# A change to a kernel

A Trainium2 kernel in raw Bass. Each change is traced through the code before it is run; then its result is given, and at the end why.

## The inputs

The reference program's inputs, by name, type and shape:

~~~text
x: float32 [8, 256, 256]
ctx_2048: float32 [8, 77, 512]
mask_BxS2_ik0: int32 [8, 77]
mask_BxS2_if0: int32 [8, 77]
L0_xattn_b: float32 [1]
L0_ffn_gate_w: float32 [256, 8]
L0_ffn_Wg: float32 [8, 256, 704]
L0_ffn_Wu: float32 [8, 256, 704]
L0_ffn_Wd: float32 [8, 704, 256]
L0_ffn_Sg: float32 [256, 352]
L0_ffn_Su: float32 [256, 352]
L0_ffn_Sd: float32 [352, 256]
L1_xattn_W_in: float32 [256, 256]
L1_xattn_b_in: float32 [256]
L1_xattn_g_res: float32 [256]
L1_xattn_g_init: float32 [512]
L1_ffn_gate_w: float32 [32, 256]
L1_ffn_e_bias: float32 [32]
L1_ffn_up_w: float32 [32, 128, 256]
L1_ffn_down_w: float32 [32, 256, 128]
L1_ffn_shared_up_w: float32 [512, 256]
L1_ffn_shared_down_w: float32 [256, 512]
~~~

## The kernel

This version passes the check below. Parts that the changes do not touch are left out, as marked.

~~~python
from contextlib import ExitStack
import numpy as np
import concourse.bass as bass
from concourse import mybir
F32 = mybir.dt.float32
BF16 = mybir.dt.bfloat16
I32 = mybir.dt.int32
U32 = mybir.dt.uint32
ALU = mybir.AluOpType
ACT = mybir.ActivationFunctionType
AX = mybir.AxisListType
P = 128
B, S, D = 8, 256, 256
NT = B * S // P
NG = NT // 4
GB = (0, 4, 8, 12, NT)
NR = len(GB) - 1
# ... lines 18 to 26 left out
TOPK = 6
RW = 300
RW0, TRASH0 = D + 4, NBLK * P + P
RK, RC, RT6 = D, D + 8, D + 40
NB1 = (B * S * TOPK + E1 * (P - 1)) // P
# ... lines 32 to 52 left out
def shape_constants():
# ... lines 54 to 75 left out
    c[:, CT6:CT6 + NT] = (np.arange(NT)[None, :] * P + np.arange(P)[:, None]) * TOPK + TRASH
# ... lines 77 to 106 left out
class Lane:
    def __init__(self, e, signals):
        self.e, self.s, self.dry = e, signals, isinstance(e, Dry)
        self.count, self.met, self.order, self.copy, self.last = {}, {}, {}, None, None
# ... lines 111 to 122 left out
    def land(self, name, *key):
        return self.up(name, key, 16)
    def wait_ge(self, name, *key):
        if any(isinstance(k, int) and k < 0 for k in key):
            return
        value = self.s.at.get((self.copy, name, key), self.s.at.get((None, name, key)))
        if value is None:
            if not self.dry:
                raise KeyError((self.copy, name, key))
            return
        home = SHARED.get(name, name)
        if self.met.get(home, 0) < value:
            self.met[home] = value
            self.e.wait_ge(self.s.sem(home), value)
    def copies(self, number, limits, body):
        count, met, order, ends = dict(self.count), dict(self.met), dict(self.order), []
# ... lines 139 to 152 left out
        self.met = {k: min(m.get(k, 0) for _, m in ends) for k in ends[0][1]}
# ... lines 154 to 175 left out
UNITS = [(c, g) for g in range(NR) for c in range(SC)]
GROUP = {i: g for g in range(NR) for i in range(GB[g], GB[g + 1])}
# ... lines 178 to 194 left out
READY = tuple(8 * g + 15 for g in range(NR - 1))
# ... lines 196 to 200 left out
for g_ in range(NR - 1):
# ... lines 202 to 242 left out
def build(nc, x, ctxt, vb, mask, plT, b0, gate0, w0, w0s, winT, b_in, g_res, g_init, gate1, e_bias, w1, consts, out):
# ... lines 244 to 248 left out
    DY1 = nc.dram_tensor("rows_out", (TRASH + B * S * TOPK, D), F32).ap()
    yd = DY[TRASH0:TRASH0 + B * S * 2, :].rearrange("(t p k) d -> t p k d", p=P, k=2)
    y6d = DY1[TRASH:TRASH + B * S * TOPK, :].rearrange("(t p k) d -> t p (k d)", p=P, k=TOPK)
    cxd = ctxt.rearrange("b k d -> k b d")
    with ExitStack() as st:
# ... lines 254 to 287 left out
        MEM = sb("MEM", [P, 38624])
# ... lines 289 to 292 left out
        ROOM = MEM[:, 23808:36904]
        CX = ROOM[0:KV, 0:4096].rearrange("k (b d) -> k b d", b=B)
        A = ROOM[:, 4096:8320]
        XNA = ROOM[:, 8320:12480].rearrange("p (t d) -> p t d", t=NT)
# ... lines 297 to 355 left out
        XR = MEM[:, 27904:27904 + NT * RW].rearrange("p (t c) -> p t c", t=NT)
# ... lines 357 to 401 left out
        def pe_program(q):
# ... lines 403 to 471 left out
            def router_turn(i, n):
# ... lines 473 to 476 left out
                for c in range(2):
                    t = e.transpose(PB[:, k, 256 + c * P:256 + (c + 1) * P], XNA[:, i, c * P:(c + 1) * P], ident)
# ... lines 479 to 510 left out
            def turn_x(n, nb):
                kind, i = item(n, nb)
                src = XS[:, i % 3, :] if kind == "b" else XNA[:, i, :] if i < EARLY else XLATE[:, i % 2, :]
# ... lines 514 to 576 left out
            def mid(g, name, b6, b7):
                a = GB[g]
# ... lines 579 to 605 left out
                if name == "t2":
                    q.wait_ge("q2", g)
                    for h, b in ((0, b6), (1, b7)):
                        idle(b)
                        for i in (a + 2 * h, a + 2 * h + 1):
                            for c in range(2):
                                t = e.transpose(PB[:, b, (2 * (i % 2) + c) * P:(2 * (i % 2) + c + 1) * P],
                                                XR[:, i, c * P:(c + 1) * P], ident)
# ... lines 614 to 669 left out
            def up1(n):
                c, g = UNITS[n]
                lo, hi = GB[g] * P, GB[g + 1] * P
# ... lines 673 to 680 left out
            def down1(n):
                c, g = UNITS[n]
                a, m = GB[g], GB[g + 1] - GB[g]
# ... lines 684 to 715 left out
            def up2(s):
# ... lines 717 to 720 left out
                q.wait_ge("drn", NR - 1)
# ... lines 722 to 747 left out
            def end1(c):
# ... lines 749 to 751 left out
                for i in range(8, NT, 2):
# ... lines 753 to 758 left out
                    for k in range(TOPK):
                        e.matmul(o, ident, Y6[place(i)][:, k * D:(k + 1) * D], start=(k == 0), stop=False)
                    q.wait_ge("drn", NR - 1)
                    e.matmul(o, ident, X[:, i, :], start=False, stop=True).then_inc(*q.mark("sum", i))
            q.copies(number1, [2 * n for n in PAIRS], end1)
        def act_program(q):
            e = q.e
            e.dma_start(CX[:, 0:2, :], cxd[:, 0:2, :]).then_inc(*q.land("in_ctx0"))
            e.dma_start(MI, mask.rearrange("b k -> (b k)").partition_broadcast(P)).then_inc(*q.land("in_mask"))
            e.dma_start(PLI, plT).then_inc(*q.land("in_pl"))
            e.dma_start(GI, g_init[0:D].partition_broadcast(KV)).then_inc(*q.land("in_gi"))
            e.dma_start(CX[:, 2:B, :], cxd[:, 2:B, :]).then_inc(*q.land("in_ctx1"))
# ... lines 771 to 800 left out
            def router_rows(i):
                q.wait_ge("norm2", i // 4)
                e.activation(XNA[:, i, 0:D], X[:, i, :], ACT.Identity, bias=BX[:, i:i + 1],
# ... lines 804 to 845 left out
            def mid(g, name, b6=2, b7=3):
                a = GB[g]
                if name in ("q1", "q2"):
                    to = XQ if name == "q1" else XR[:, a:a + 4, 0:D]
# ... lines 850 to 897 left out
            def up1(n):
                c, g = UNITS[n]
                w = (GB[g + 1] - GB[g]) * P
# ... lines 901 to 919 left out
            def step(s, n_pairs):
                if 0 <= s - 2 < n_pairs:
# ... lines 922 to 924 left out
                    q.wait_ge("gy", NR - 1)
                    for b in (2 * r, 2 * r + 1):
                        q.wait_ge(f"yb{b % 16}", b - 16)
# ... lines 928 to 942 left out
            def end1(c):
# ... lines 944 to 946 left out
                for i in range(8, NT, 2):
# ... lines 948 to 951 left out
                    e.dma_start(od[:, i:i + 2, :], X[:, i:i + 2, :]).then_inc(*q.land("out_b", i))
            q.copies(number1, [2 * n for n in PAIRS], end1)
        def dve_program(q):
# ... lines 955 to 1184 left out
            e.reciprocal(XNA[:, :, D + 2], PR[:, 0, :]).then_inc(*q.mark("l0_v"))
            q.wait_ge(*q.last)
            e.scalar_tensor_tensor(XNA[:, :, D + 3], PR[:, 1, :], -1.0, XNA[:, :, D + 2], ALU.add, ALU.mult).then_inc(
# ... lines 1188 to 1247 left out
            e.tensor_copy(XNA[:, :, D], SF[:, 0, :])
            e.tensor_copy(XNA[:, :, D + 1], CC[:, CT0:CT0 + NT])
# ... lines 1250 to 1334 left out
            def norm2(g, name, scale, shift, *off):
                a, b = GB[g], GB[g + 1]
# ... lines 1337 to 1340 left out
            def mid(g, name, b6=2, b7=3):
                a, b = GB[g], GB[g + 1]
# ... lines 1343 to 1386 left out
            def route_init():
# ... lines 1388 to 1407 left out
                e.memset(XR[:, :, RT6:RW], 0.0).then_inc(*q.mark("mid_v"))
                q.wait_ge(*q.last)
                e.tensor_copy(XR[:, :, RT6], CC[:, CT6:CT6 + NT]).then_inc(*q.mark("mid_v"))
# ... lines 1411 to 1413 left out
            def picks(g):
# ... lines 1415 to 1450 left out
                top(scb, rep, TOPK)
                q.wait_ge(*q.last)
                e.tensor_tensor(smb, s32, rep[:, :, 0:32], ALU.is_gt).then_inc(*q.mark("smb", g))
            def shares(g):
                a, b = GB[g], GB[g + 1]
# ... lines 1456 to 1465 left out
                e.scalar_tensor_tensor(XR[:, a:b, RC:RC + 32], cmb, 2.5, bc(den, 32), ALU.mult, ALU.mult)
            def slots(g, b7):
                a, b = GB[g], GB[g + 1]
# ... lines 1469 to 1504 left out
                for i in range(a, b):
                    t = e.max(XR[:, i, RK:RK + 8], tt[:, i - a, :])
                t.then_inc(*q.mark("mid_v"))
                q.wait_ge(*q.last)
                e.tensor_copy(SLOT1[:, a:b, :], XR[:, a:b, RK:RK + 8]).then_inc(*q.mark("slot1", g))
# ... lines 1510 to 1543 left out
            def behind_blocks(g, name, *banks):
                mid(g, name, *banks)
                if name == "left":
                    pages_left(g)
                    if g == NR - 1:
# ... lines 1549 to 1551 left out
            def number_pages():
                q.wait_ge("base", NR - 1)
# ... lines 1554 to 1566 left out
            def down1(n):
                c, g = UNITS[n]
                a, m = GB[g], GB[g + 1] - GB[g]
# ... lines 1570 to 1603 left out
                e.tensor_tensor(PT6[:, m, :], xb[:, :, RT6], POS[:, a:a + 4], ALU.max).then_inc(*q.mark("l1_v"))
                q.wait_ge(*q.last)
                e.tensor_tensor(DST[:, a:a + 4], PT6[:, m, :], KK[:, m, :], ALU.add)
                e.tensor_reduce(WT[:, a:a + 4], OH[:, m, :, :], AX.X, ALU.add).then_inc(*q.mark("mq", k))
            def weights2(s):
                q.wait_ge("bu", s - 4)
                for j in range(2):
                    t = e.tensor_copy(WUP[s % 4][:, j, :], W1E[:, bass.ds(expert(packed, 2 * s + j), 1), 0:256].rearrange(
                        "p e c -> p (e c)"))
                t.then_inc(*q.mark("bw", s))
            def sum_rows(i):
                y = Y6[place(i)]
                q.wait_ge(f"l6_{place(i)}", i)
                e.tensor_tensor(y[:, 0:3 * D], y[:, 0:3 * D], y[:, 3 * D:6 * D], ALU.add).then_inc(*q.mark("l1_v"))
                q.wait_ge(*q.last)
                e.tensor_tensor(y[:, 0:D], y[:, 0:D], y[:, D:2 * D], ALU.add).then_inc(*q.mark("l1_v"))
                t = q.last
                yield
                q.wait_ge(*t)
                e.tensor_tensor(y[:, 0:D], y[:, 0:D], y[:, 2 * D:3 * D], ALU.add).then_inc(*q.mark("l1_v"))
                q.wait_ge(*q.last)
                q.wait_ge("drn", GROUP[i])
                e.tensor_tensor(X[:, i, :], X[:, i, :], y[:, 0:D], ALU.add).then_inc(*q.mark("sv", i))
                yield
            running = [None]
            def step(s, n_pairs):
                if s < 0:
                    q.wait_ge("tabe")
                    for j in range(4):
                        q.wait_ge(f"w1{j}", 8 * j + 7)
                for k in range(0 if s < 0 else s + 3, min(s + 4, n_pairs)):
                    if k % 2 == 0:
                        packed[k // 2] = four_experts(q, k // 2)
                    weights2(k)
                if s + 1 < n_pairs and (s + 1) % 2 == 0:
                    meta1((s + 1) // 2)
                if 0 <= s < n_pairs:
                    ht = HT1[:, s % 3, :, :].rearrange("p b c -> p (b c)")
                    q.wait_ge("brl", s)
                    e.tensor_tensor(ht, ht, PB[:, 4 + s % 4, 0:256], ALU.mult).then_inc(*q.mark("bh", s))
                if s in SUM6:
                    running[0] = sum_rows(SUM6[s])
                    next(running[0])
                if s - 2 in SUM6:
                    whole(running[0])
                if s in (54, 56):
                    whole(sum_rows(s // 2 - 21))
            for s in range(-1, COMMON):
                step(s, 58)
            def end1(c):
                n_pairs = PAIRS[c]
                for s in range(COMMON, n_pairs + 2):
                    step(s, n_pairs)
                for i in range(9, NT, 2):
                    whole(sum_rows(i))
            q.copies(number1, [2 * n for n in PAIRS], end1)
        def pool_program(q):
            e = q.e
            e.memset(ONB[:], 1.0).then_inc(*q.mark("set", "onb"))
            e.memset(WK[:, 2512:3744], 0.0).then_inc(*q.mark("set", "kb0"))
            e.memset(SSW[:, :, NH * KV:], 0.0).then_inc(*q.mark("set", "pad"))
            e.memset(ZERO, 0.0).then_inc(*q.mark("set", "zero"))
            e.memset(SELA, 1.0).then_inc(*q.mark("set", "sela"))
            q.wait_ge("in_cc")
            e.tensor_scalar(CT2B, CC[:, CT2:CT2 + 2 * S], 1.0, 0.0, ALU.mult, ALU.add).then_inc(*q.mark("set", "ct2"))
            for n in range(NT + 7):
                if 0 <= n - 1 < NT:
                    i = n - 1
                    s = SS[:, i % 2, :, :]
                    q.wait_ge("mx", i)
                    e.tensor_tensor(s, s, M8[:].unsqueeze(2).broadcast_to([P, NH, KV]), ALU.subtract).then_inc(
                        *q.mark("s2", i))
                if 0 <= n - 3 < NT:
                    i = n - 3
                    q.wait_ge("o1", i)
                    e.tensor_tensor(X[:, i, :], X[:, i, :], OT.rearrange("p h d -> p (h d)"), ALU.add).then_inc(
                        *q.mark("o2", i))
            q.wait_ge("st", NT - 1)
            e.memset(HB[0:IR, :, 5 * P:6 * P], 0.0).then_inc(*q.mark("hb0"))
            q.wait_ge("slot0")
# ... lines 1684 to 1689 stand in the diff
            def scatter(n, nb):
                kind, i = item(n, nb)
                if kind == "b":
                    q.wait_ge("y", n)
                    q.wait_ge("to", n)
                    e.indirect_dma_start(
                        out=DY, out_offset=bass.IndirectOffsetOnAxis(ap=DEST[:, i:i + 1], axis=0),
                        in_=YS[:, i % 2, :], in_offset=None).then_inc(*q.land(f"ys{i % 2}", i))
            def rows_out(g, lo, hi):
                q.wait_ge("slot1", g)
# ... lines 1700 to 1705 stand in the diff
            def block_iteration(n, nb):
                scatter(n, nb)
                kind, i = item(n, nb)
                if kind == "b":
                    for g in range(2):
                        k = i - READY[g] - 8
                        if 0 <= k < 5 and (g == 0 or i < nb - 2):
                            rows_out(g, 5 * k, min(5 * k + 5, 24))
            for n in range(SPLIT - 1):
                block_iteration(n, NBLK)
            q.wait_ge("tab")
            number = e.value_load(TAB[0:1, NBLK:NBLK + 1], min_val=0, max_val=P)
            def end0(c):
                nb = BLOCKS[c]
                last, count = EARLY + nb - 1, EARLY + nb + LATE
                for n in range(SPLIT - 1, count):
                    block_iteration(n, nb)
                    if n == last:
                        e.memset(ONF, 1.0).then_inc(*q.mark("set1", "ones"))
                        rows_out(1, min(5 * (nb - 2 - READY[1] - 8), 24), 24)
                for g in range(2, NR):
                    rows_out(g, 0, 24)
            q.copies(number, BLOCKS, end0)
            q.wait_ge("pgs")
            number1 = e.value_load(PAGES, min_val=0, max_val=P)
            def step(s, n_pairs):
                if 0 <= s - 2 < n_pairs:
                    r = s - 2
# ... lines 1734 to 1739 stand in the diff
            for s in range(-1, COMMON):
                step(s, 58)
            def end1(c):
                n_pairs = PAIRS[c]
                for s in range(COMMON, n_pairs + 2):
                    step(s, n_pairs)
            q.copies(number1, [2 * n for n in PAIRS], end1)
        def sp_program(q):
            e = q.e
            e.dma_start(X[:, 0:4, :], xd[:, 0:4, :]).then_inc(*q.land("in_x0"))
            e.dma_start(CC[:, 0:P], consts[:, 0:P]).then_inc(*q.land("in_id"))
            e.dma_start(B0[:], b0.partition_broadcast(P)).then_inc(*q.land("in_b0"))
            e.dma_start(CC[:, P:NC_], consts[:, P:NC_]).then_inc(*q.land("in_cc"))
            e.dma_start(VB[:, 0:2, :], vb[:, 0:2, :]).then_inc(*q.land("in_v0"))
            for g in range(1, NG):
                e.dma_start(X[:, 4 * g:4 * g + 4, :], xd[:, 4 * g:4 * g + 4, :]).then_inc(*q.land(f"in_x{g}"))
                if g == 2:
                    e.dma_start(VB[:, 2:B, :], vb[:, 2:B, :]).then_inc(*q.land("in_v1"))
            e.dma_start(EB[:], e_bias.partition_broadcast(P)).then_inc(*q.land("in_sm", 0))
            e.dma_start(GR[:], g_res).then_inc(*q.land("in_sm", 1))
            e.dma_start(G0[:], gate0).then_inc(*q.land("in_sm", 2))
            e.dma_start(G1[:], gate1).then_inc(*q.land("in_sm", 3))
            e.dma_start(DPA[KV:KV + 1, :, :], b_in.unsqueeze(0).unsqueeze(0).broadcast_to([1, B, D])).then_inc(
                *q.land("in_bin"))
            e.dma_start(WS[:], w0s).then_inc(*q.land("in_ws"))
            for j in range(2):
                e.dma_start(DW[:, 4 * j:4 * j + 4, :],
                            w0[4 * j:4 * j + 4, :, 4 * I0:WE].rearrange("e p c -> p e c")).then_inc(*q.land("in_dw", j))
            q.wait_ge("set", "zero")
            e.dma_start(DX.rearrange("(n p) d -> p n d", p=P), ZERO.unsqueeze(1).broadcast_to([P, NBLK, RW0])).then_inc(
                *q.land("zeroed"))
            for k in range(32):
                e.dma_start(DX1[1 + 4 * P * k:1 + 4 * P * (k + 1), :].rearrange("(n p) d -> p n d", p=P),
                            consts[:, NC_:NC_ + RW].unsqueeze(1).broadcast_to([P, 4, RW])).then_inc(*q.land("clear", k))
            def fetch(n, nb):
                kind, i = item(n, nb)
                if kind == "b":
                    for g in range(NG):
                        q.wait_ge(f"sent{g}", 4 * g + 3, 1)
                    q.wait_ge("tab")
                    if i >= 3:
                        q.wait_ge("tx", n - 3)
                        q.wait_ge("to", n - 3)
                    e.dma_start(XS[:, i % 3, :], DX[i * P:(i + 1) * P, :]).then_inc(*q.land(f"xs{i % 3}", i))
            regs = {}
            def up_weights(i, m, nb):
                if i < nb:
                    q.wait_ge("tab")
                    if i not in regs:
                        regs[i] = e.value_load(TAB[0:1, i:i + 1], min_val=0, max_val=E0 - 1)
                    q.wait_ge(f"up{m}", EARLY + i - 3 + m if i >= 3 - m else -1)
                    lo, hi = ((0, 7 * P), (7 * P, 11 * P))[m]
                    e.dma_start(UPW[m][i % (3 - m)],
                                w0[bass.ds(regs[i], 1), :, 0:4 * I0].rearrange("e p (k c) -> p (e k) c", k=2)[:, :, lo:hi]
                                ).then_inc(*q.land(f"uw{m}{i % (3 - m)}", i))
            def gather(g, last):
                q.wait_ge("gy", g - 1)
                q.wait_ge(f"ys{last % 2}", last)
                q.wait_ge(f"ys{(last - 1) % 2}", last - 1)
                for i in range(4):
                    e.dma_start(GY[:, i, :, :], yd[GB[g] + i]).then_inc(*q.land(f"ga{i}", GB[g] + i))
            def block_iteration(n, nb):
                i = n - EARLY
                if i == SUM_AT[2]:
                    gather(2, READY[2] - 1)
                if n + 3 < EARLY + nb:
                    fetch(n + 3, nb)
                if i < -1:
                    return
                if i == -1:
                    up_weights(0, 0, nb)
                    up_weights(0, 1, nb)
                    up_weights(1, 0, nb)
                else:
                    up_weights(i + 1, 1, nb)
                    up_weights(i + 2, 0, nb)
                if i == 4:
                    q.wait_ge("tx", EARLY - 1)
                    e.dma_start(WIN, winT).then_inc(*q.land("in_win"))
                if i < BLOCKS[0] and i in GATHER:
                    gather(GATHER[i], READY[GATHER[i]] - 1)
            for n in range(SPLIT):
                block_iteration(n, NBLK)
            q.wait_ge("tab")
            number = e.value_load(TAB[0:1, NBLK:NBLK + 1], min_val=0, max_val=P)
            unloaded, first_regs = [], dict(regs)
            def load_expert(*after):
                if unloaded:
                    k = unloaded.pop(0)
                    q.wait_ge(*after)
                    e.dma_start(W1E[:, k, :], w1[SC + k]).then_inc(*q.land(f"w1{k // 8}", k))
            def up1(n):
                load_expert("u1", n)
                load_expert("u1", n)
            def end0(c):
                nb = BLOCKS[c]
                last = EARLY + nb - 1
                unloaded[:] = range(E1)
                regs.clear()
                regs.update(first_regs)
                for n in range(SPLIT, last + 1):
                    block_iteration(n, nb)
                q.wait_ge("dn", last)
                e.dma_start(W1S, w1[0:SC].rearrange("c p n -> p c n")).then_inc(*q.land("in_w1s"))
                gather(3, nb - 1)
                tail(nb, skip, skip, skip, skip, up1, skip)
            q.copies(number, BLOCKS, end0)
            q.wait_ge("pgs")
            number1 = e.value_load(PAGES, min_val=0, max_val=P)
            def fetch1(s):
                a = 2 * s % 12
                q.wait_ge("wi", NR - 1, 1)
                for g in range(NR):
                    q.wait_ge(f"rows{g}", GB[g + 1] - 1, TOPK - 1)
                q.wait_ge("bt", s - 6)
                q.wait_ge("mq", (s - 6) // 2)
                e.dma_start(XB[:, a:a + 2, :],
                            DX1[1 + 2 * s * P:1 + (2 * s + 2) * P, :].rearrange("(n p) d -> p n d", p=P)).then_inc(
                    *q.land(f"xb{s % 6}", s))
            def fetch6(i, pairs):
                if i < 10:
                    q.wait_ge("sv", i - 5)
                else:
                    q.wait_ge("bd", pairs - 1)
                q.wait_ge("u1", len(UNITS) - 1)
                upto = 6 * GB[GROUP[i] + 1] + 31
                upto = upto if upto < 112 else 2 * pairs - 1
                for b in range(upto - 15, upto + 1):
                    q.wait_ge(f"yb{b % 16}", b)
                e.dma_start(Y6[place(i)], y6d[i]).then_inc(*q.land(f"l6_{place(i)}", i))
            def store(i):
                q.wait_ge("sv", i + 1)
                e.dma_start(od[:, i:i + 2, :], X[:, i:i + 2, :]).then_inc(*q.land("out_a", i))
            fetched = 6
            for s in range(6):
                fetch1(s)
            def step(s, n_pairs, fetched):
                for k in range(fetched, min(s + 8, n_pairs + n_pairs % 2)):
                    fetch1(k)
                    fetched = k + 1
                if s in FETCH6:
                    fetch6(FETCH6[s], n_pairs)
                if s - 3 in SUM6 and SUM6[s - 3] % 2:
                    store(SUM6[s - 3] - 1)
                if s == 56:
                    store(6)
                return fetched
            for s in range(-1, COMMON):
                fetched = step(s, 58, fetched)
            def end1(c):
                n_pairs, k = PAIRS[c], fetched
                for s in range(COMMON, n_pairs + 2):
                    k = step(s, n_pairs, k)
                for i in range(10, NT):
                    fetch6(i, n_pairs)
            q.copies(number1, [2 * n for n in PAIRS], end1)
            q.wait_ge("out_a", 6)
            q.wait_ge("out_b", NT - 2)
        at_ = [0]
        def room(n, w):
            a = at_[0]
            at_[0] += n * w
            return SCW[:, a:a + n * w].rearrange("p (t e) -> p t e", t=n)
        scb, rep = room(4, 40), room(4, 40)
        mx, sm2 = room(4, 16), room(4, 16)
        gs, gr = room(4, 12), room(4, 12)
        ga, gb = room(4, 8), room(4, 8)
        m8r = room(4, 8)
        cmb, tt, over = (MB1[:, a:a + 128].rearrange("p (t e) -> p t e", t=4) for a in (256, 384, 576))
        smb = MB1[:, 512:576].bitcast(BF16).rearrange("p (t e) -> p t e", t=4)
        wide = MB1[:, 704:832].rearrange("p (e m) -> p e m", e=E1)
        den = MB1[:, 832:836]
        for program in (pe_program, dve_program, act_program, pool_program, sp_program):
            program(Lane(Dry(), signals))
        with nc.Block() as block:
            @block.tensor
            def _(e):
                pe_program(Lane(e, signals))
            @block.vector
            def _(e):
                dve_program(Lane(e, signals))
            @block.scalar
            def _(e):
                act_program(Lane(e, signals))
            @block.gpsimd
            def _(e):
                pool_program(Lane(e, signals))
            @block.sync
            def _(e):
                sp_program(Lane(e, signals))
def rows(a):
    return np.moveaxis(a.reshape(*a.shape[:-2], 2, P, a.shape[-1]), -3, -2).reshape(*a.shape[:-2], P, -1)
def weights_l0(i):
    d = np.asarray(i["L0_ffn_Wd"])
    d = np.concatenate([d[:, 0:5 * P], np.zeros((E0, P - IR, D), np.float32), d[:, 5 * P:]], 1).reshape(E0, 6, P, D)
    g, u = (np.asarray(i["L0_ffn_W" + n]) for n in "gu")
    w = [rows(np.concatenate([g, u[..., 5 * P:], u[..., 4 * P:5 * P], u[..., 0:4 * P]], -1)),
# ... lines 1937 to 1939 left out
    ws = [rows(np.asarray(i["L0_ffn_Sg"])), rows(np.asarray(i["L0_ffn_Su"])), s.reshape(P, -1)]
# ... lines 1941 to 1949 left out
    for c, h, to, a, m in SPANS:
# ... lines 1951 to 1980 left out
~~~

## The check

Each version is built for the chip and then run in the instruction-level simulator with its race detector on. The run must end, and the outputs must be finite and agree with the reference within bounds. A version can fail by a data race, a semaphore race, a deadlock, NaN or inf, wrong values, a read of memory that it has not written, or a refusal by the build. The simulator fills memory that was never written with NaN and refuses most reads of bytes that still belong to an earlier tile.

## Change 1, to the kernel above

~~~diff
--- before.py
+++ after.py
@@ -1684,6 +1684,7 @@
             q.wait_ge("zeroed")
             for i in range(NT):
                 for k in range(2):
+                    q.wait_ge(f"sent{max(i - 1, 0) // 4}", i - 1, k)
                     e.indirect_dma_start(
                         out=DX, out_offset=bass.IndirectOffsetOnAxis(ap=SLOT[:, k, i:i + 1], axis=0),
                         in_=XNA[:, i, :], in_offset=None).then_inc(*q.land(f"sent{i // 4}", i, k))
@@ -1700,6 +1701,8 @@
                 q.wait_ge("clear", 31)
                 for r in range(lo, hi):
                     i, j = GB[g] + r // TOPK, r % TOPK
+                    if r >= 2:
+                        q.wait_ge(f"rows{g}", GB[g] + (r - 2) // TOPK, (r - 2) % TOPK)
                     e.indirect_dma_start(
                         out=DX1, out_offset=bass.IndirectOffsetOnAxis(ap=SLOT1[:, i, j:j + 1], axis=0),
                         in_=XR[:, i, :], in_offset=None).then_inc(*q.land(f"rows{g}", i, j))
@@ -1734,6 +1737,7 @@
                     q.wait_ge("by", r)
                     q.wait_ge("mq", r // 2)
                     for b in (2 * r, 2 * r + 1):
+                        q.wait_ge(f"yb{(b - 2) % 16}", b - 2)
                         e.indirect_dma_start(
                             out=DY1, out_offset=bass.IndirectOffsetOnAxis(ap=DST[:, b:b + 1], axis=0),
                             in_=YB[b // 8 % 2][:, b % 8, :], in_offset=None).then_inc(*q.land(f"yb{b % 16}", b))
~~~

### Trace

1. Hunks in order.
   - Hunk 1 adds, before each layer-0 `indirect_dma_start` into `DX`, `q.wait_ge(f"sent{max(i - 1, 0) // 4}", i - 1, k)`. It touches the semaphores `sent0` to `sent3`.
   - Hunk 2 adds, in `rows_out` for `r >= 2`, a wait on `rows{g}` for transfer `r - 2`. The buffers are `DX1`, `XR` and `SLOT1`.
   - Hunk 3 adds, before each `YB` scatter into `DY1`, a wait on `yb{(b - 2) % 16}` for key `b - 2`.
   - No buffer, shape or operand changes. Only waits on the Pool queue are new.

2. Hunk 1, names and keys. The increment is `.then_inc(*q.land(f"sent{i // 4}", i, k))`, and `land` raises by 16.
   - For i=0 the key holds -1, and `wait_ge` returns on `k < 0`.
   - For i=1 the name is `sent0` with keys (0,0) and (0,1), both issued earlier on this queue.
   - For i=4 the name is `sent0` with key (3,k), and for i=15 it is `sent3` with key (14,k). These match the group that counted them.
   - The awaited transfer is always two issues earlier in program order, so no wait depends on its own successor. This closes deadlock for this hunk.

3. Hunk 1, values. Eight transfers share `sent0`, and program order gives (0,0)=16, (0,1)=32, (1,0)=48, up to (3,1)=128. The count-up code stands in left-out lines 111 to 122, but `land` passes 16 and `wait_ge` looks up one value per key.
   - At i=1, k=0 the queue has issued (0,0) and (0,1), with no wait between them. The new wait is `sent0 >= 16`.

4. Question: can anything other than (0,0) raise `sent0` to 16? Yes. (0,1) is in flight and adds to the same semaphore.
   - The Trainium skill's page on DMA states that the 16 engines post their +1 independently, and that when two DMAs in flight share a semaphore, a wait for the earlier one's total can pass on the later one's early completions.
   - For example, 10 increments from (0,0) and 6 from (0,1) make 16 while part of (0,0) has not landed.
   - Being on one Pool queue does not help, because the same page says that nothing orders DMAs across the 16 engines.
   - So the wait at value 16 can be met by different sets of increments.

5. The same place on later trips.
   - i=1, k=1 waits for 32 while (1,0) is in flight on `sent0`: the same fault.
   - i=2, k=0 waits for 48 with (1,1) in flight.
   - i=4, k=0 waits for 112 with (3,1) in flight.
   - i=4, k=1 waits for 128, the last total of `sent0`, while (4,0) counts on `sent1`. That wait is sound.
   - The printed reader of the old form, `q.wait_ge(f"sent{g}", 4 * g + 3, 1)` in `fetch`, asks only for the full 128, which needs every increment. The new intermediate totals have no such protection.

6. Hunk 2. `rows{g}` counts 24 transfers per group, since `GB[g + 1] - GB[g]` is 4 and `TOPK` is 6.
   - At r=2 the wait is key (`GB[g]`, 0), value 16, with r=0 and r=1 issued on the same semaphore. At r=12 it is r=10, value 176, with r=11 in flight. At r=23 it is r=21, value 352, with r=22 in flight.
   - Every one of these is short of 384 and has a neighbour adding to the same count, so the pattern of step 4 repeats.
   - The indices are right: (r-2)//6 and (r-2)%6 name the transfer two back, even where `rows_out` resumes at `lo=5`. No cycle arises.

7. Hunk 3. At b=0 and b=1 the key is negative and the wait drops out. At b=2 the wait is on `yb0` for b=0, at b=17 on `yb15` for b=15, and at b=18 on `yb0` for b=16.
   - Neighbours b-1 and b-2 use different semaphores.
   - The next user of `yb{(b - 2) % 16}` is b+14, which the Pool queue issues only after this wait. One transfer is in flight per semaphore, so each total can be met only by its own increments. This hunk is sound.

8. Data hazards. All three hunks only add waits, so no former ordering is lost. The new Pool delay precedes increments that others await, and nothing awaited here depends on those readers.

9. Weighing. Hunk 1 is met first, at i=1, k=0: a wait for 16 on `sent0` with two unordered 16-count transfers feeding it. It holds on every schedule in which the second is issued before the wait, and program order makes that always so. Hunk 2 would repeat it later. The forecast is that the race detector reports a semaphore race on `sent0`. The remaining doubt is whether the simulator treats one Pool queue's completions as ordered, which would let the version run clean.

Verdict before the run: it fails with a semaphore race (chance of passing: 10 in 100).

### Result

The version failed with a semaphore race.

~~~text
SemaphoreRace: Pool (I-20661) waits for semaphore $178 s_sent0 >= 16, which can be met by Pool (I-20655) (incremented it to 16) and also by Pool (I-20658) (incremented it to 32): on hardware the wait may pass after either.
~~~

## Trying a fix

Steps 4 and 5 found this fault: `s_sent0 >= 16` is met by I-20655, transfer (0,0), or by I-20658, transfer (0,1). Step 6 names its twin on `rows{g}`. A repair needs counts covering everything issued, so each wait moves to pair boundaries, keeping at most two of a loop's transfers in flight.

~~~diff
--- before.py
+++ after.py
@@ -1684,6 +1684,6 @@
             q.wait_ge("zeroed")
             for i in range(NT):
+                q.wait_ge(f"sent{max(i - 1, 0) // 4}", i - 1, 1)
                 for k in range(2):
-                    q.wait_ge(f"sent{max(i - 1, 0) // 4}", i - 1, k)
                     e.indirect_dma_start(
                         out=DX, out_offset=bass.IndirectOffsetOnAxis(ap=SLOT[:, k, i:i + 1], axis=0),
@@ -1702,6 +1702,6 @@
                 for r in range(lo, hi):
                     i, j = GB[g] + r // TOPK, r % TOPK
-                    if r >= 2:
-                        q.wait_ge(f"rows{g}", GB[g] + (r - 2) // TOPK, (r - 2) % TOPK)
+                    if r >= 2 and r % 2 == 0:
+                        q.wait_ge(f"rows{g}", GB[g] + (r - 1) // TOPK, (r - 1) % TOPK)
                     e.indirect_dma_start(
                         out=DX1, out_offset=bass.IndirectOffsetOnAxis(ap=SLOT1[:, i, j:j + 1], axis=0),
~~~

At i=1 the wait becomes `sent0 >= 32`, which needs both issued transfers; at r=2 `rows{g}` likewise needs 32. Later increments on either semaphore are issued after the wait. Keys, names and totals stay as they were, so the full-count readers in `fetch` and `fetch1` still match, and no wait looks forward. The remaining risk is a fault in the `yb` waits or in left-out lines that the first message hid; step 7 argues against the former. Chance of passing: 88 in 100.

The patched version passed the check.

The run confirms that pair-boundary waits pass the check; the patched version was not run on a chip. The patch cures the fault and gives up the overlap between neighbouring pairs. "A repair needs counts covering everything issued" is too strong: an issued increment that the wait leaves uncounted is also safe when it is ordered after the counted ones, and one transfer in flight per semaphore serves too, as `yb` shows. At `r = 0` of group 3 no wait covers the last pair of group 2, so four `DX1` scatters may be in flight there.

## Why change 1 failed

The deciding rule is in the Trainium skill's page on DMA: each of sixteen engines posts its own +1, so two transfers in flight on one semaphore can make up a total from a mixture.

On a chip the wait can indeed pass early, but no printed access relies on it. The first kernel issued these scatters without it, and its readers wait for full totals (128 on `sent{g}`, 384 on `rows{g}`), which need every increment. So the early pass only loosens the pacing; not run on a chip.

The trace in hindsight. Steps 3 and 4 decided it, and both hold. Recounted: (1,0) reaches 48, (3,0) 112 and (3,1) 128; the changed waits on `rows{g}` at r=2, 12 and 23 are 16, 176 and 352 of 384. The result settles the doubt of step 9: for this wait the checker does not take the completions of two transfers of one Pool queue, issued with no wait between them, as ordered. The first run named only `s_sent0`, so the twin in `rows_out` rests on the code; the patched version moves both waits to pair boundaries. It keeps the `yb` wait that step 7 cleared. Steps 3 and 7 rest partly on the left-out counting code and `SHARED` map.

To carry over. When a wait is added for an intermediate total of a DMA semaphore, check which other transfers on that semaphore may be in flight at the wait. An increment that the wait does not count is safe if it is ordered after the wait, or after the increments that the wait counts; if it is ordered after neither, the total is ambiguous.
